# A change to a kernel

A Trainium2 kernel in raw Bass. Each change is traced through the code before it is run; then its result is given, and at the end why.

## The inputs

From the reference program:

~~~python
kernel_name = 'mk_decoder_preln_d1_seqx_r4_1d4873'
~~~

The reference program's inputs, by name, type and shape:

~~~text
x: float32 [8, 256, 256]
ctx_1024: float32 [8, 256, 256]
L0_attn_W_K: float32 [256, 256]
L0_attn_W_V: float32 [256, 256]
L0_attn_W1: float32 [64, 256]
L0_attn_W2: float32 [256, 64]
L0_attn_m1: float32 [64, 256]
L0_attn_m2: float32 [256, 64]
L0_xattn_Wq: float32 [256, 256]
L0_xattn_bq: float32 [256]
L0_xattn_Wk: float32 [256, 256]
L0_xattn_bk: float32 [256]
L0_xattn_Wv: float32 [256, 256]
L0_xattn_bv: float32 [256]
L0_ffn_Wqkv: float32 [6, 256, 3072]
L0_ffn_q_scale: float32 [6, 64]
L0_ffn_k_scale: float32 [6, 64]
L0_ffn_Wo: float32 [6, 1024, 256]
L0_ffn_ln_g: float32 [6, 256]
L0_ffn_ln_b: float32 [6, 256]
L0_ffn_W1: float32 [6, 256, 1364]
L0_ffn_b1: float32 [6, 1364]
L0_ffn_W2: float32 [6, 682, 256]
L0_ffn_b2: float32 [6, 256]
~~~

## The kernel

This version passes the check below. Parts that the changes do not touch are left out, as marked.

~~~python
import concourse.bass as bass
from concourse import mybir
from contextlib import ExitStack
FP32 = mybir.dt.float32
FP32R = mybir.dt.float32r
ALU = mybir.AluOpType
ACT = mybir.ActivationFunctionType
AXIS_X = mybir.AxisListType.X
P = 128
BATCH, TOKENS, DIM = 8, 256, 256
TILES = TOKENS // P
HALVES = DIM // P
MEMORY = 64
DEPTH, HEADS, HEAD_DIM, WINDOW = 6, 16, 64, 64
INNER = HEADS * HEAD_DIM
FFN = int(DIM * 4 * 2 / 3)
FFN_TILES = (FFN + P - 1) // P
FFN_REST = FFN - (FFN_TILES - 1) * P
# ... lines 19 to 23 left out
PAIRS = HEADS // 2
GROUPS = 2
GROUP_HEADS = HEADS // GROUPS
GROUP = GROUP_HEADS * HEAD_DIM
W1_COLS = 2 * FFN + FFN_TILES * P - FFN
BAND = TILES * P
# ... lines 30 to 32 left out
WIDE_FILLS = 7
WEIGHT_PIECES = (6, 6, 4, 3, 3, 3)
# ... lines 35 to 40 stand in the diff
    2: [("unit", 1, 3), ("rotate", 1, 2), ("turn", 1, 0)],
    3: [("rotate", 1, 3), ("project_out", 0), ("turn", 1, 1)],
# ... lines 43 to 49 left out
    11: [("value", 0), ("rotate", 0, 3), ("turn", 0, 1), ("unit", 0, 4), ("low", 0)],
    12: [("value", 1), ("down", 0), ("turn", 0, 2), ("low", 1)],
    13: [("value", 2), ("down", 1), ("turn", 0, 3), ("low", 2)],
# ... lines 53 to 64 stand in the diff
for _tick in range(HEADS):
    for _item in SCHEDULE[_tick]:
# ... lines 67 to 69 left out
def wait(eng, semaphore, value):
    if not isinstance(value, int) or value > 0:
        eng.wait_ge(semaphore, value)
def wait_apart(eng, semaphore, value, passed):
    eng.wait_ge(semaphore, value)
# ... lines 75 to 85 stand in the diff
        if isinstance(self.n, int) and HEADS * self.n + t - lag < 0:
            return None
        if not self.attend and t >= lag:
            return None
        return HEADS * self.n + t - lag
    def dense(self, t):
        for item in SCHEDULE[t]:
            kind = item[0]
            if kind in ("unit", "rotate", "turn"):
                if (self.late if item[1] else self.early):
                    yield item
            elif kind == "input":
                if self.early:
# ... lines 99 to 114 stand in the diff
                  switch="ffn", next_batch=1, ffn_batch=BATCH - 1))
    last = DEPTH - 1
    with eng.Fori(1, BATCH - 1) as b:
        slot(Slot(last * BATCH + b, last, next_batch=b + 1, ffn_batch=b - 1))
# ... lines 119 to 125 stand in the diff
        self.D = D
        self.qkv = two("w_qkv", [P, HALVES, 3, GROUPS, GROUP])
        self.out = two("w_out", [P, PAIRS, DIM])
        self.up = two("w_up", [P, HALVES, W1_COLS])
# ... lines 130 to 143 stand in the diff
        if blk < 2:
            return [[(s[:, k, c], self.qkv[0][:, k, c, blk, :], self.qkv[1][:, k, c, blk, :])] for k in range(HALVES) for c in range(3)]
        if blk == 2:
            return [[(s[:, k:k + 2], self.out[0][:, k:k + 2], self.out[1][:, k:k + 2])] for k in range(0, PAIRS, 2)]
        if blk < 5:
            pieces = []
            for a in range(0, FFN, 2 * P):
                b = min(a + 2 * P, FFN)
                at = FFN if blk == 3 else 0
                pieces.append([(s[:, :, a:b], self.up[0][:, :, at + a:at + b], self.up[1][:, :, at + a:at + b])])
            return pieces
# ... lines 155 to 188 stand in the diff
            return ctx.enter_context(nc.sbuf_tensor(name, shape, dt))
        def sem(name):
            return ctx.enter_context(nc.semaphore(name))
# ... lines 192 to 246 left out
        def _(sp):
            for k in range(QUAD):
                sp.dma_start(x[k][:], as_tiles(D["x"][k])).then_inc(x_in[0], 16)
            sp.dma_start(T["ident"][:], D["ident"]).then_inc(weights_in, 16)
            sp.dma_start(T["mask"][:], D["mask"]).then_inc(weights_in, 16)
            for dst, src in ((wk_mem, "mem_wk"), (w1t_mem, "mem_w1t"), (wq, "cross_wq"), (wk, "cross_wk"), (wv, "cross_wv")):
                sp.dma_start(dst[:], D[src].rearrange("(k p) n -> p k n", p=P)).then_inc(weights_in, 16)
            sp.dma_start(w2t_mem[:], D["mem_w2t"]).then_inc(weights_in, 16)
            sp.dma_start(bqk[:], D["cross_bqk"]).then_inc(weights_in, 16)
            sp.dma_start(bv[:], D["cross_bv"].broadcast_to([P, DIM])).then_inc(weights_in, 16)
            def load_context(k):
                sp.dma_start(ctxT[k % QUAD][:], D["ctxT"][k].rearrange("(k p) t -> p k t", p=P)).then_inc(ctx_in, 16)
            for k in range(QUAD):
                load_context(k)
# ... lines 261 to 273 stand in the diff
                    sp.dma_start(as_tiles(D["x2"][k]), x[k][:]).then_inc(x2_stored, 16)
                for j in range(QUAD):
                    k = i * QUAD + j
                    sp.wait_ge(normed, ln_index(i, 2, j) + 1)
                    sp.dma_start(as_tiles(D["y"][k]), y[j][:]).then_inc(y_stored, 16)
            sp.wait_ge(x2_stored, BATCH * 16)
            sp.wait_ge(y_stored, BATCH * 16)
# ... lines 281 to 355 left out
        def _(act):
            for i in range(QUADS):
                for j in range(QUAD):
# ... lines 359 to 365 stand in the diff
                for j in range(QUAD):
                    act.wait_ge(kv_ready, i * (2 * QUAD) + j + 1)
# ... lines 368 to 370 left out
                    last.then_inc(k_out, 1)
                for j in range(QUAD):
# ... lines 373 to 379 stand in the diff
                        act.wait_ge(y_stored, i * (16 * QUAD))
                    for m in range(HALVES):
                        last = act.activation(qT[j][:, m, :], bank[j][0][:, m, :], ACT.Identity, bias=bqk[:, m:m + 1])
                    last.then_inc(q_out, 1)
                for j in range(QUAD):
                    act.wait_ge(shift, i * QUAD + j + 1)
                    for t in range(TILES):
                        last = act.activation(pr[j][:, t, :], bank[j][1][:, t, :], ACT.Exp, bias=nb[j][:, t:t + 1],
# ... lines 388 to 394 stand in the diff
        @block.gpsimd
        def _(pool):
# ... lines 397 to 400 left out
            for i, s in LN_ORDER:
                for j in range(QUAD):
                    k = ln_index(i, s, j)
                    wait_apart(pool, moments, k + 1, passed)
                    pool.tensor_scalar(mv[j][:, :, 1], mv[j][:, :, 1], EPS, None, ALU.add).then_inc(pool_step, 1)
                    pool.wait_ge(pool_step, k + 2)
# ... lines 407 to 413 stand in the diff
            dve.tensor_copy(hidden_w[:], bank[0][1][:, :, 0:MEMORY]).then_inc(folded, 1)
# ... lines 415 to 434 left out
            for i in range(QUADS):
# ... lines 436 to 445 left out
                for j in range(QUAD):
# ... lines 447 to 450 left out
                    dve.tensor_scalar(nb[j][:], mx[j][:], -(DIM ** -0.5), None, ALU.mult).then_inc(shift, 1)
# ... lines 452 to 465 left out
def layers(nc, T, D, W):
    with ExitStack() as ctx:
        def sb(name, shape, dt=FP32):
            return ctx.enter_context(nc.sbuf_tensor(name, shape, dt))
        def sem(name):
            return ctx.enter_context(nc.semaphore(name))
        w_qkv, w_out, w_up, w_down = W.qkv, W.out, W.up, W.down
# ... lines 473 to 501 left out
        project = [ctx.enter_context(nc.psum_tensor(f"project{i}", [P, GROUP], FP32)) for i in range(2)]
        score = [ctx.enter_context(nc.psum_tensor(f"score{i}", [P, GROUP], FP32)) for i in range(2)]
        turned = ctx.enter_context(nc.psum_tensor("turned", [P, GROUP], FP32))
# ... lines 505 to 511 stand in the diff
        filled, act_read, dve_read = sem("filled"), sem("act_read"), sem("dve_read")
# ... lines 513 to 518 left out
        attn_projected, acc_read, shifted = sem("attn_projected"), sem("acc_read"), sem("shifted")
        ln_stated, ln_moments, ln_root, ln_done = sem("ln_stated"), sem("ln_moments"), sem("ln_root"), sem("ln_done")
        ln_floor = sem("ln_floor")
        wide_filled, wide_read = sem("wide_filled"), sem("wide_read")
        xn_high, xn_low = sem("xn_high"), sem("xn_low")
        h_high, h_low, h_used, res_ready = sem("h_high"), sem("h_low"), sem("h_used"), sem("res_ready")
# ... lines 525 to 532 left out
        def turn_fill(m, g, u):
# ... lines 534 to 544 stand in the diff
                wait(sp, parts_ready, layer * (BATCH * ROTATIONS))
                sp.dma_start(tables[:], D["rope"]).then_inc(tables_loaded, 16)
            def load_scales(layer):
                wait(sp, tables_built, layer)
                sp.dma_start(qk_scales[:], D["qk_scales"][layer].rearrange("(a b c) -> a b c", a=2, b=2).unsqueeze(0)
                             .broadcast_to([P, 2, 2, HEAD_DIM // 2])).then_inc(scales_loaded, 16)
            def load_mid(m, g):
                sp.wait_ge(act_read, unit_fill(m, g, 5))
                cols = slice(g * GROUP, (g + 1) * GROUP)
                sp.dma_start(v_mid[0:WINDOW, cols], v[WINDOW:P, 0, cols]).then_inc(mid_loaded, 16)
                sp.dma_start(v_mid[WINDOW:P, cols], v[0:WINDOW, 1, cols]).then_inc(mid_loaded, 16)
            def load_params(layer):
# ... lines 557 to 562 stand in the diff
                if s.early:
                    wait(sp, filled, n * FILLS + 2)
                    sp.dma_start(y_in[:], as_tiles(D["y"][s.next_batch])).then_inc(y_loaded, 16)
                if isinstance(n, int) and n == -1:
                    load_tables(0)
                    load_scales(0)
                    load_params(0)
# ... lines 570 to 575 stand in the diff
                    wait(sp, acc_read, f * 2 + 1 + 1)
                    if s.last:
                        sp.wait_ge(res_ready, f)
                    else:
                        wait(sp, xn_low, f + 1)
                    sp.dma_start(xn[1:SHIFT_WIDE + 1, :, P:DIM], res[0:SHIFT_WIDE, :, P:DIM]).then_inc(shifted, 16)
                    sp.dma_start(xn[SHIFT_WIDE + 1:P, :, P:DIM], res[SHIFT_WIDE:P - 1, :, P:DIM]).then_inc(shifted, 16)
                    sp.dma_start(xn[0:1, 1, P:DIM], res[P - 1:P, 0, P:DIM]).then_inc(shifted, 16)
# ... lines 584 to 610 stand in the diff
            PASSES = ((0, 0), (1, 0), (0, 1))
            def bank_free(x, m):
# ... lines 613 to 618 left out
                wait(pe, act_read, step * FILLS + y)
                if y <= DVE_READS:
                    wait(pe, dve_read, step * DVE_READS + y)
            def dense(s, item):
                n, kind = s.n, item[0]
# ... lines 624 to 632 left out
                elif kind == "unit":
                    g, u = item[1:]
# ... lines 635 to 641 stand in the diff
                    x = 2 + 10 * g + UNIT_AT[g][u]
# ... lines 643 to 648 left out
                elif kind == "turn":
# ... lines 650 to 655 left out
                    for p in range(4):
                        cols = slice(p * P, (p + 1) * P)
                        if u % 2:
                            last = pe.transpose(bank[:, cols], with_cos[:, u, cols], ident[:])
                        else:
                            pe.matmul(bank[:, cols], with_cos[:, u, cols], ident[:], start=True, stop=False, is_transpose=True)
                            last = pe.matmul(bank[:, cols], with_sin[:, u, cols], ident[:], start=False, stop=True, is_transpose=True)
                    last.then_inc(filled, 1)
# ... lines 664 to 670 stand in the diff
                        for a, w in PASSES:
                            last = pe.matmul(acc[:, t, :], oT[a][:, p, t * P:(t + 1) * P], w_out[w][:, p, :],
                                             start=(p == 0 and (a, w) == PASSES[0]), stop=(p == PAIRS - 1 and (a, w) == PASSES[-1]))
                    if t == TILES - 1:
                        last.then_inc(attn_projected, 1)
                elif kind == "norm_turn":
                    pe.wait_ge(ln_done, f + 1)
                    wait(pe, wide_read, f * WIDE_FILLS + 1)
# ... lines 679 to 681 left out
                    last.then_inc(wide_filled, 1)
                elif kind in ("gate", "value"):
# ... lines 684 to 691 stand in the diff
                        for h in range(HALVES):
                            for a, w in PASSES:
                                last = pe.matmul(wide[:, k, :], w_up[w][:, h, col:col + P], xnT[a][:, h, :],
                                                 start=(h == 0 and (a, w) == PASSES[0]), stop=(h == HALVES - 1 and (a, w) == PASSES[-1]))
                    last.then_inc(wide_filled, 1)
# ... lines 697 to 703 stand in the diff
                        j = 2 * i + k
                        rows = P if j < FFN_TILES - 1 else FFN_REST
# ... lines 706 to 710 left out
                    last.then_inc(h_used, 1)
            def pair_scores(s, t, H):
# ... lines 713 to 715 left out
                wait(pe, scores_masked, H)
                sides = [slice(HEAD_DIM * side, HEAD_DIM * side + HEAD_DIM) for side in range(2)]
                pe.sem_inc(passed, 1)
# ... lines 719 to 725 left out
            def turn_pair(t, H):
                pe.wait_ge(probs_scaled, H + 1)
                wait(pe, probsT_copied, H - 1)
# ... lines 729 to 733 left out
            def pair_mix(n, t, H, Q):
# ... lines 735 to 738 left out
                wait(pe, out_split, Q)
# ... lines 740 to 743 left out
                for o, cols, pT in sides:
                    pe.matmul(o[:, P:P + WINDOW], v_mid[:, cols], pT[:, P:P + WINDOW], start=True, stop=True)
                for o, cols, pT in sides:
# ... lines 747 to 752 stand in the diff
                        pair_scores(s, t, s.head(t, 0))
                    if t % 2 == 0 and s.head(t, 4) is not None:
                        pair_mix(s.n, (t - 4) % HEADS, s.head(t, 4), s.n * PAIRS + (t - 4) // 2)
                    if t % 2 == 1 and s.head(t, 2) is not None:
                        turn_pair((t - 2) % HEADS, s.head(t, 2))
                    for item in s.dense(t):
                        dense(s, item)
            pe.sem_inc(h_used, 1)
            run_slots(pe, slot)
        @block.scalar
        def _(act):
            def dense(s, item):
                n, kind = s.n, item[0]
                f = n - 1
                if kind == "input":
                    m = n + 1
                    for h in range(HALVES):
                        act.wait_ge(filled, m * FILLS + h + 1)
                        act.copy(xT[0][:, h, h:h + TOKENS], project[h][:, 0:TOKENS]).then_inc(act_read, 1)
                elif kind == "unit":
# ... lines 773 to 776 left out
                    if u < 4:
# ... lines 778 to 782 left out
                        act.copy(with_cos[:, u, :], bank[:]).then_inc(act_read, 1)
                    else:
                        wait(act, mixed, m * HEADS - HEADS + GROUP_HEADS * (g + 1) if not (isinstance(m, int) and m == 0) else 0)
                        act.copy(v[:, u - 4, g * GROUP:(g + 1) * GROUP], bank[:]).then_inc(act_read, 1)
                elif kind == "turn":
# ... lines 788 to 792 left out
                    dst = (kT if u % 2 else qT)[:, 4 * g:4 * g + 4, (u // 2) * P:(u // 2 + 1) * P]
                    act.copy(dst, bank[:].rearrange("p (a b) -> p a b", a=4)).then_inc(act_read, 1)
                elif kind == "norm_turn":
                    act.wait_ge(wide_filled, f * WIDE_FILLS + 1)
                    act.wait_ge(params_loaded, s.layer * 32 + 32)
                    at = 2 * FFN_TILES
# ... lines 799 to 804 left out
                elif kind == "gate":
                    i = item[1]
                    act.wait_ge(wide_filled, f * WIDE_FILLS + 2 + i)
                    if i == 0:
                        wait(act, h_low, f * 3 + 1)
# ... lines 810 to 814 left out
                elif kind == "value":
                    i = item[1]
                    act.wait_ge(wide_read, f * WIDE_FILLS + 5 + i + 1)
                    wait(act, h_used, f * 3 + i + 1)
                    if i < 2:
                        act.copy(hT[0][:], gates[:, 2 * i:2 * i + 2, :]).then_inc(h_high, 1)
                    else:
                        act.copy(hT[0][:, 0, :], gates[:, 4, :])
                        act.copy(hT[0][0:FFN_REST, 1, :], gates[0:FFN_REST, 5, :]).then_inc(h_high, 1)
            def slot(s):
                if isinstance(s.n, int) and s.n == -1:
                    act.wait_ge(cleared, 2)
                for t in range(HEADS):
                    H = s.head(t, 2)
                    if H is not None and t % 2 == 1:
                        act.wait_ge(probs_turned, H + 1)
                        wait(act, mixed, H - 1)
                        act.copy(probsT[:].rearrange("p a b -> p (a b)"), turned[:]).then_inc(probsT_copied, 2)
                    H = s.head(t, 4)
                    if H is not None and t % 2 == 0:
                        pair = ((t - 4) % HEADS) // 2
                        act.wait_ge(mixed, H + 2)
                        if pair == 0:
                            wait(act, attn_projected, s.n)
                        act.copy(oT[0][:, pair, :], mix[:, pair % 2, :]).then_inc(out_high, 1)
                    H = s.head(t, 0)
                    if H is not None:
                        act.wait_ge(scores_masked, H + 1)
                        for i in range(TILES):
                            cols = slice(i * P, (i + 1) * P)
                            last = act.activation(probs[:, t % 4, cols], probs[:, t % 4, cols], ACT.Exp,
                                                  bias=shift[:, t % 2, i:i + 1], scale=-1.0, accum_out=sums[:, t % 4, i:i + 1])
# ... lines 847 to 855 stand in the diff
            pool.memset(xn[0:1, 0, P:DIM], 0.0).then_inc(row_cleared, 1)
            for part in range(2):
                pool.memset(xT[part][:].bitcast(FP32), 0.0).then_inc(cleared, 1)
            def dense(s, item):
                n, kind = s.n, item[0]
                f = n - 1
                if kind == "rotate":
# ... lines 863 to 865 left out
                    if u % 2 == 0:
                        wait(pool, scores_masked, m * HEADS - HEADS + GROUP_HEADS * (g + 1) if not (isinstance(m, int) and m == 0) else 0)
# ... lines 868 to 884 left out
                elif kind == "norm_turn":
                    wait_apart(pool, xn_low, f + 1 + 1, passed)
                    if not s.last:
                        pool.memset(xn[0:1, 0, P:DIM], 0.0).then_inc(row_cleared, 1)
                    pool.wait_ge(params_loaded, s.layer * 32 + 32)
                    add = pool.tensor_tensor(res[:], res[:], b_down[:].unsqueeze(1).broadcast_to([P, TILES, DIM]), ALU.add)
                    if s.last:
                        add.then_inc(bias_added, 1)
                        pool.wait_ge(bias_added, s.ffn_batch + 1)
                        pool.wait_ge(x2_loaded, s.ffn_batch * 16 + 16)
                        add = pool.tensor_tensor(res[:], res[:], xn[:], ALU.add)
                        add.then_inc(x2_added, 1)
                        pool.wait_ge(x2_added, s.ffn_batch + 1)
                        pool.sem_inc(res_ready, 1)
                        pool.memset(xn[0:1, 0, P:DIM], 0.0).then_inc(row_cleared, 1)
                    else:
                        add.then_inc(res_ready, 1)
            def slot(s):
# ... lines 903 to 908 stand in the diff
            def build_tables(layer):
                dve.wait_ge(scales_loaded, layer * 16 + 16)
                dve.wait_ge(tables_loaded, layer * 16 + 16)
                for part in range(2):
                    scale = qk_scales[:, part].unsqueeze(1).broadcast_to([P, TILES, 2, HEAD_DIM // 2])
                    for k, sc in ((0, scale), (1, scale[:, :, ::-1, :])):
                        last = dve.tensor_tensor(tables[:, 2 * part + k].rearrange("p t (a b) -> p t a b", a=2),
                                                 tables[:, 2 * part + k].rearrange("p t (a b) -> p t a b", a=2), sc, ALU.mult)
                last.then_inc(tables_built, 1)
                dve.wait_ge(tables_built, layer + 1)
            def dense(s, item):
                n, kind = s.n, item[0]
                f = n - 1
                if kind == "input":
                    m = n + 1
                    for h in range(HALVES):
                        dve.wait_ge(act_read, m * FILLS + h + 1)
                        dve.tensor_tensor(xT[1][:, h, h:h + TOKENS], project[h][:, 0:TOKENS], xT[0][:, h, h:h + TOKENS].bitcast(FP32),
                                          ALU.subtract).then_inc(dve_read, 1)
                elif kind == "rotate":
# ... lines 929 to 935 left out
                    def table(k):
# ... lines 937 to 945 left out
                    dve.tensor_tensor(heads(with_cos[:, u, :]), heads(with_cos[:, u, :]), table(2 * c), ALU.mult).then_inc(parts_ready, 1)
# ... lines 947 to 984 left out
                elif kind == "low":
# ... lines 986 to 989 left out
                    else:
                        dve.tensor_tensor(hT[1][:, 0, :], gates[:, 4, :], hT[0][:, 0, :].bitcast(FP32), ALU.subtract)
                        dve.tensor_tensor(hT[1][0:FFN_REST, 1, :], gates[0:FFN_REST, 5, :], hT[0][0:FFN_REST, 1, :].bitcast(FP32),
                                          ALU.subtract).then_inc(h_low, 1)
                elif kind == "residual":
                    dve.wait_ge(h_used, f * 3 + 3 + 1)
                    dve.wait_ge(res_ready, f + 1)
                    dve.tensor_tensor(res[:], acc[:], res[:], ALU.add).then_inc(acc_read, 1)
            def slot(s):
                if isinstance(s.n, int) and s.n == -1:
                    build_tables(0)
                for t in range(HEADS):
                    h4 = (t - 1) % 4
                    before = s.head(t, 1)
                    if before is not None:
                        dve.wait_ge(exp_done, before + 1)
                        dve.reciprocal(inv_sums[:, h4, :], sums[:, h4, :]).then_inc(sums_inverted, 1)
                    H = s.head(t, 0)
                    if H is not None:
                        if t % GROUP_HEADS == 0:
                            dve.wait_ge(rotated, s.n * ROTATIONS + 4 * (t // GROUP_HEADS) + 4)
                        dve.wait_ge(scores_ready, H + 1)
                        wait(dve, probs_turned, H - 3)
                        dve.sem_inc(passed, 1)
                        for i, (a, b) in enumerate(((0, P), (P, BAND))):
                            last = dve.tensor_tensor_reduce(out=probs[:, t % 4, a:b], in0=score[t % 2][:, a:b], in1=mask[:, a:b],
                                                            scale=query_scale[:, i, t:t + 1], scalar=3e38, op0=ALU.add, op1=ALU.min,
                                                            accum_out=shift[:, t % 2, i:i + 1])
                        last.then_inc(scores_masked, 1)
                    if before is not None:
                        dve.wait_ge(sums_inverted, before + 1)
                        for i, (a, b) in enumerate(((0, P), (P, BAND))):
                            last = dve.tensor_scalar(probs[:, h4, a:b], probs[:, h4, a:b], inv_sums[:, h4, i:i + 1], None, ALU.mult)
                        last.then_inc(probs_scaled, 1)
                    if t % 2 == 0 and s.head(t, 4) is not None:
                        pair = ((t - 4) % HEADS) // 2
                        dve.wait_ge(out_high, s.n * PAIRS + (t - 4) // 2 + 1)
                        dve.tensor_tensor(oT[1][:, pair, :], mix[:, pair % 2, :], oT[0][:, pair, :].bitcast(FP32),
# ... lines 1028 to 1037 stand in the diff
def decoder_kernel(nc, D):
    with ExitStack() as ctx:
        T = {
            "ident": ctx.enter_context(nc.sbuf_tensor("ident", [P, P], FP32)),
            "mask": ctx.enter_context(nc.sbuf_tensor("mask", [P, BAND], FP32)),
            "half": ctx.enter_context(nc.sbuf_tensor("half", [P, GROUP_HEADS], FP32)),
        }
        W = Weights(nc, ctx, D)
# ... lines 1046 to 1068 left out
def kernel(**inputs):
# ... lines 1070 to 1072 left out
    a = {k: np.asarray(v) for k, v in inputs.items()}
    def columns(rows):
        tiles = (rows.shape[1] + P - 1) // P
# ... lines 1076 to 1081 stand in the diff
        "ctxT": a["ctx_1024"].transpose(0, 2, 1),
        "mem_wk": a["L0_attn_W_K"],
        "mem_w1t": a["L0_attn_W1"].T,
        "mem_w2t": a["L0_attn_W2"].T,
        "cross_wq": a["L0_xattn_Wq"],
        "cross_wk": a["L0_xattn_Wk"],
# ... lines 1088 to 1097 stand in the diff
        "qk_scales": np.concatenate([a["L0_ffn_q_scale"], a["L0_ffn_k_scale"]], axis=1),
    }
    arrays.update(shape_constants())
    arrays = {k: np.ascontiguousarray(v) for k, v in arrays.items()}
    nc = bacc.Bacc("TRN2", target_bir_lowering=False, num_devices=1)
# ... lines 1103 to 1108 stand in the diff
    r = run_bass_kernel_spmd(nc, [{f"in_{name}": v for name, v in arrays.items()}], core_ids=[0])
    return r.results[0]["out"]
~~~

## The check

Each version is built for the chip and then run in the instruction-level simulator with its race detector on. The run must end, and the outputs must be finite and agree with the reference within bounds. A version can fail by a data race, a semaphore race, a deadlock, NaN or inf, wrong values, a read of memory that it has not written, or a refusal by the build. The simulator fills memory that was never written with NaN and refuses most reads of bytes that still belong to an earlier tile.

## Change 1, to the kernel above

~~~diff
--- before.py
+++ after.py
@@ -35,6 +35,12 @@
 LAYER_PIECES = sum(WEIGHT_PIECES)
 PIECES_UPTO = [sum(WEIGHT_PIECES[:blk]) for blk in range(len(WEIGHT_PIECES) + 1)]
 WEIGHT_LOADS = (32, 64, 80, 112, 112, 144)
+LAYER_COLS = (HALVES * 3 * GROUP, HALVES * 3 * GROUP, PAIRS * DIM, HALVES * FFN, HALVES * FFN, FFN_TILES * DIM)
+COLS_UPTO = [sum(LAYER_COLS[:blk]) for blk in range(len(LAYER_COLS) + 1)]
+SLOT_CHUNKS, CHUNK_PIECES = 2, 2
+LAYER_CHUNKS = SLOT_CHUNKS * (BATCH - 2)
+CHUNK = COLS_UPTO[-1] // LAYER_CHUNKS
+PIECE = CHUNK // CHUNK_PIECES
 SCHEDULE = {
     0: [("unit", 1, 0)],
     1: [("rotate", 1, 0), ("unit", 1, 1), ("rotate", 1, 1), ("unit", 1, 2)],
@@ -53,12 +59,8 @@
     14: [("down", 2)],
     15: [("unit", 0, 5), ("residual",)],
 }
-SPLITS = {
-    "projections": {0: [(0, 0), (0, 1)], 3: [(0, 2), (0, 3)], 4: [(0, 4), (0, 5)],
-                    8: [(1, 0)], 9: [(1, 1)], 11: [(1, 2)], 12: [(1, 3)], 13: [(1, 4)], 14: [(1, 5)]},
-    "ffn": {7: [(2, 0), (2, 1)], 8: [(2, 2), (2, 3)], 11: [(3, 0), (3, 1)], 12: [(3, 2)], 13: [(4, 0), (4, 1)],
-            14: [(4, 2), (5, 0)], 15: [(5, 1), (5, 2)]},
-}
+SPLIT_HIGH = {3: [(0, 0), (0, 1)], 12: [(1, 0)], 13: [(1, 1)]}
+SPLIT_LOW = {4: [(0, 0), (0, 1)], 14: [(1, 0)], 15: [(1, 1)]}
 TABLES_TICK = 6
 SHIFT_WIDE = 112
 UNIT_AT, TRANSPOSE_AT = [{}, {}], [{}, {}]
@@ -75,11 +77,12 @@
     eng.sem_inc(passed, 1)
 class Slot:
     def __init__(self, n, layer=0, attend=True, ffn=True, late=True, early=True,
-                 late_layer=None, early_layer=None, switch=None, next_batch=None, ffn_batch=None):
+                 late_layer=None, early_layer=None, switch=None, next_batch=None, ffn_batch=None, chunk=None):
         self.n, self.layer, self.attend, self.ffn, self.late, self.early = n, layer, attend, ffn, late, early
         self.late_layer = layer if late_layer is None else late_layer
         self.early_layer = layer if early_layer is None else early_layer
         self.switch = switch
+        self.chunk = chunk
         self.last = isinstance(layer, int) and layer == DEPTH - 1
         self.next_batch, self.ffn_batch = next_batch, ffn_batch
     def head(self, t, lag):
@@ -99,16 +102,14 @@
                     yield item
             elif self.ffn:
                 yield item
-    def splits(self, t):
-        return SPLITS.get(self.switch, {}).get(t, [])
-def run_slots(eng, slot, before_layer=None):
+    def splits(self, table, t):
+        return table.get(t, []) if self.chunk is not None else []
+def run_slots(eng, slot):
     slot(Slot(-1, attend=False, ffn=False, late=False, next_batch=0))
     slot(Slot(0, ffn=False, next_batch=1))
     with eng.Fori(0, DEPTH - 1) as layer:
-        if before_layer:
-            before_layer(layer)
         with eng.Fori(1, BATCH - 1) as b:
-            slot(Slot(layer * BATCH + b, layer, next_batch=b + 1, ffn_batch=b - 1))
+            slot(Slot(layer * BATCH + b, layer, next_batch=b + 1, ffn_batch=b - 1, chunk=(b - 1) * SLOT_CHUNKS))
         slot(Slot(layer * BATCH + (BATCH - 1), layer, early_layer=layer + 1, switch="projections",
                   next_batch=0, ffn_batch=BATCH - 2))
         slot(Slot(layer * BATCH + BATCH, layer, late_layer=layer + 1, early_layer=layer + 1,
@@ -119,7 +120,7 @@
     slot(Slot(STEPS - 1, last, early=False, ffn_batch=BATCH - 2))
     slot(Slot(STEPS, last, attend=False, late=False, early=False, ffn_batch=BATCH - 1))
 class Weights:
-    STAGING = HALVES * 3 * GROUP
+    STAGING = (SLOT_CHUNKS + 1) * CHUNK
     def __init__(self, nc, ctx, D):
         def two(name, shape):
             return [ctx.enter_context(nc.sbuf_tensor(f"{name}{part}", shape, FP32R)) for part in range(2)]
@@ -130,14 +131,18 @@
         self.down = two("w_down", [P, FFN_TILES, DIM])
         self.staging = ctx.enter_context(nc.sbuf_tensor("staging", [P, self.STAGING], FP32))
         self.loaded, self.high, self.low = (ctx.enter_context(nc.semaphore(name)) for name in ("w_loaded", "w_high", "w_low"))
+        self.raw_loaded, self.chunk_high, self.chunk_low = (ctx.enter_context(nc.semaphore(name))
+                                                            for name in ("raw_loaded", "chunk_high", "chunk_low"))
+        self.chunk_stored = ctx.enter_context(nc.semaphore("chunk_stored"))
+        self.fetched = [ctx.enter_context(nc.semaphore(f"w_fetched{blk}")) for blk in range(len(LAYER_COLS))]
     def staged(self, blk):
         if blk < 2:
-            return self.staging[:].rearrange("p (k c n) -> p k c n", k=HALVES, c=3)
+            return self.staging[:, 0:HALVES * 3 * GROUP].rearrange("p (k c n) -> p k c n", k=HALVES, c=3)
         if blk == 2:
             return self.staging[:, 0:PAIRS * DIM].rearrange("p (k n) -> p k n", k=PAIRS)
         if blk == 5:
             return self.staging[:, 0:FFN_TILES * DIM].rearrange("p (k n) -> p k n", k=FFN_TILES)
-        at = 0 if blk == 3 else self.STAGING - HALVES * FFN
+        at = 0 if blk == 3 else HALVES * 3 * GROUP - HALVES * FFN
         return self.staging[:, at:at + HALVES * FFN].rearrange("p (k n) -> p k n", k=HALVES)
     def split_views(self, blk):
         s = self.staged(blk)
@@ -155,34 +160,73 @@
         pieces = [[(s[:, k:k + 2], self.down[0][:, k:k + 2], self.down[1][:, k:k + 2])] for k in (0, 2)]
         return pieces + [[(s[0:rows, k], self.down[0][0:rows, k], self.down[1][0:rows, k])
                           for k, rows in ((FFN_TILES - 2, P), (FFN_TILES - 1, FFN_REST))]]
-    def stage(self, sp, blk, layer):
+    def stage(self, sp, blk):
         if blk != 4:
-            wait(sp, self.low, layer * LAYER_PIECES + PIECES_UPTO[4 if blk == 5 else blk])
+            wait(sp, self.low, PIECES_UPTO[4 if blk == 5 else blk])
         dst = self.staged(blk)
         if blk < 2:
-            src = self.D["w_qkv"][layer].rearrange("(k p) (c g n) -> k p c g n", p=P, c=3, g=GROUPS)
+            src = self.D["w_qkv"].rearrange("(k p) (c g n) -> k p c g n", p=P, c=3, g=GROUPS)
             for k in range(HALVES):
                 sp.dma_start(dst[:, k], src[k, :, :, blk, :]).then_inc(self.loaded, 16)
         elif blk == 2:
-            sp.dma_start(dst, self.D["w_out"][layer].rearrange("(k p) n -> p k n", p=P)).then_inc(self.loaded, 16)
+            sp.dma_start(dst, self.D["w_out"].rearrange("(k p) n -> p k n", p=P)).then_inc(self.loaded, 16)
         elif blk < 5:
             cols = slice(FFN, 2 * FFN) if blk == 3 else slice(0, FFN)
-            sp.dma_start(dst, self.D["w_up"][layer][:, cols].rearrange("(k p) n -> p k n", p=P)).then_inc(self.loaded, 16)
+            sp.dma_start(dst, self.D["w_up"][:, cols].rearrange("(k p) n -> p k n", p=P)).then_inc(self.loaded, 16)
         else:
             full = (FFN_TILES - 1) * P
             sp.dma_start(dst[:, 0:FFN_TILES - 1],
-                         self.D["w_down"][layer][0:full, :].rearrange("(k p) n -> p k n", p=P)).then_inc(self.loaded, 16)
-            sp.dma_start(dst[0:FFN_REST, FFN_TILES - 1], self.D["w_down"][layer][full:FFN, :]).then_inc(self.loaded, 16)
-    def split_high(self, act, blk, piece, layer):
-        act.wait_ge(self.loaded, layer * WEIGHT_LOADS[-1] + WEIGHT_LOADS[blk])
+                         self.D["w_down"][0:full, :].rearrange("(k p) n -> p k n", p=P)).then_inc(self.loaded, 16)
+            sp.dma_start(dst[0:FFN_REST, FFN_TILES - 1], self.D["w_down"][full:FFN, :]).then_inc(self.loaded, 16)
+    def split_high(self, act, blk, piece):
+        act.wait_ge(self.loaded, WEIGHT_LOADS[blk])
         for raw, high, _ in self.split_views(blk)[piece]:
             last = act.copy(high, raw)
         last.then_inc(self.high, 1)
-    def split_low(self, dve, blk, piece, layer):
-        dve.wait_ge(self.high, layer * LAYER_PIECES + PIECES_UPTO[blk] + piece + 1)
+    def split_low(self, eng, blk, piece):
+        eng.wait_ge(self.high, PIECES_UPTO[blk] + piece + 1)
         for raw, high, low in self.split_views(blk)[piece]:
-            last = dve.tensor_tensor(low, raw, high.bitcast(FP32), ALU.subtract)
+            last = eng.tensor_tensor(low, raw, high.bitcast(FP32), ALU.subtract)
         last.then_inc(self.low, 1)
+    def chunk_views(self, h, piece=None):
+        a, b = (0, CHUNK) if piece is None else (piece * PIECE, (piece + 1) * PIECE)
+        return self.staging[:, h * CHUNK + a:h * CHUNK + b], self.staging[:, SLOT_CHUNKS * CHUNK + a:SLOT_CHUNKS * CHUNK + b]
+    def chunk_at(self, layer, chunk, h):
+        return layer * LAYER_CHUNKS + chunk + h
+    def load_chunk(self, sp, layer, chunk, h):
+        wait(sp, self.chunk_stored, self.chunk_at(layer, chunk, 0) * 32 + 1)
+        sp.dma_start(self.chunk_views(h)[0], self.D["w_next"][layer][:, chunk + h, :]).then_inc(self.raw_loaded, 16)
+    def chunk_split_high(self, act, layer, chunk, h, piece):
+        if piece == 0:
+            act.wait_ge(self.raw_loaded, self.chunk_at(layer, chunk, 0) * 16 + SLOT_CHUNKS * 16)
+            act.wait_ge(self.chunk_stored, self.chunk_at(layer, chunk, h) * 32 + 1)
+        raw, high = self.chunk_views(h, piece)
+        act.copy(high.bitcast(FP32R), raw).then_inc(self.chunk_high, 1)
+    def chunk_split_low(self, pool, layer, chunk, h, piece):
+        pool.wait_ge(self.chunk_high, self.chunk_at(layer, chunk, h) * CHUNK_PIECES + piece + 1)
+        raw, high = self.chunk_views(h, piece)
+        pool.tensor_tensor(raw.bitcast(FP32R), raw, high, ALU.subtract).then_inc(self.chunk_low, 1)
+    def store_chunk(self, sp, layer, chunk, h):
+        raw, high = self.chunk_views(h)
+        sp.wait_ge(self.chunk_high, self.chunk_at(layer, chunk, h) * CHUNK_PIECES + CHUNK_PIECES)
+        sp.dma_start(self.D["w_parts"][layer, 0][:, chunk + h, :], high).then_inc(self.chunk_stored, 16)
+        sp.wait_ge(self.chunk_low, self.chunk_at(layer, chunk, h) * CHUNK_PIECES + CHUNK_PIECES)
+        sp.dma_start(self.D["w_parts"][layer, 1][:, chunk + h, :], raw).then_inc(self.chunk_stored, 16)
+    def fetch(self, sp, blk, layer):
+        sp.wait_ge(self.chunk_stored, layer * (LAYER_CHUNKS * 32) + LAYER_CHUNKS * 32 + 1)
+        for part in range(2):
+            cols = self.D["w_parts"][layer, part].rearrange("p c n -> p (c n)")[:, COLS_UPTO[blk]:COLS_UPTO[blk + 1]]
+            if blk < 2:
+                dst = self.qkv[part][:, :, :, blk, :]
+                cols = cols.rearrange("p (k c n) -> p k c n", k=HALVES, c=3)
+            elif blk == 2:
+                dst, cols = self.out[part][:], cols.rearrange("p (k n) -> p k n", k=PAIRS)
+            elif blk < 5:
+                dst = self.up[part][:, :, FFN:2 * FFN] if blk == 3 else self.up[part][:, :, 0:FFN]
+                cols = cols.rearrange("p (k n) -> p k n", k=HALVES)
+            else:
+                dst, cols = self.down[part][:], cols.rearrange("p (k n) -> p k n", k=FFN_TILES)
+            sp.dma_start(dst.bitcast(FP32), cols).then_inc(self.fetched[blk], 16)
 def front(nc, T, D, W):
     with ExitStack() as ctx:
         def sb(name, shape, dt=FP32):
@@ -261,13 +305,13 @@
             for k in range(QUAD, BATCH):
                 sp.dma_start(x[k][:], as_tiles(D["x"][k])).then_inc(x_in[1], 16)
             for blk in range(len(WEIGHT_PIECES) - 1):
-                W.stage(sp, blk, 0)
+                W.stage(sp, blk)
             for i in range(QUADS):
                 if i > 0:
                     sp.wait_ge(kv_ready, i * (2 * QUAD))
                     for j in range(QUAD):
                         load_context(i * QUAD + j)
-                    W.stage(sp, len(WEIGHT_PIECES) - 1, 0)
+                    W.stage(sp, len(WEIGHT_PIECES) - 1)
                 for j in range(QUAD):
                     k = i * QUAD + j
                     sp.wait_ge(cross_added, k + 1)
@@ -359,7 +403,7 @@
                     act.wait_ge(turned, (i * 2 + 0) * QUAD + j + 1)
                     act.copy(xnT[j][:], bank[j][0][:]).then_inc(turned_out, 1)
                 for piece in range(WEIGHT_PIECES[3 * i]):
-                    W.split_high(act, 3 * i, piece, 0)
+                    W.split_high(act, 3 * i, piece)
                 for j in range(QUAD):
                     act.wait_ge(hid_ready, i * QUAD + j + 1)
                     act.activation(hidT[j][:], bank[j][1][0:MEMORY, 0, :], ACT.Gelu).then_inc(hid_act, 1)
@@ -373,7 +417,7 @@
                     act.wait_ge(turned, (i * 2 + 1) * QUAD + j + 1)
                     act.copy(xnT[j][:], bank[j][0][:]).then_inc(turned_out, 1)
                 for piece in range(WEIGHT_PIECES[1 + 3 * i]):
-                    W.split_high(act, 1 + 3 * i, piece, 0)
+                    W.split_high(act, 1 + 3 * i, piece)
                 for j in range(QUAD):
                     act.wait_ge(q_ready, i * QUAD + j + 1)
                     if i > 0:
@@ -388,7 +432,7 @@
                                               scale=DIM ** -0.5, accum_out=sm[j][:, t:t + 1])
                     last.then_inc(probs, 1)
                 for piece in range(WEIGHT_PIECES[2 + 3 * i]):
-                    W.split_high(act, 2 + 3 * i, piece, 0)
+                    W.split_high(act, 2 + 3 * i, piece)
                 for j in range(QUAD):
                     act.wait_ge(probs_turned, i * QUAD + j + 1)
                     act.copy(prT[j][:], bank[j][0][:]).then_inc(probs_out, 1)
@@ -407,7 +451,7 @@
                     pool.tensor_tensor(rstd[j][:], mv[j][:, :, 1], T["half"][:, 0:TILES], ALU.pow).then_inc(root, 1)
                 for blk in {(0, 0): (0,), (0, 1): (1, 2), (0, 2): (3,), (1, 1): (4, 5)}.get((i, s), ()):
                     for piece in range(WEIGHT_PIECES[blk]):
-                        W.split_low(pool, blk, piece, 0)
+                        W.split_low(pool, blk, piece)
         @block.vector
         def _(dve):
             dve.wait_ge(folded_ready, 1)
@@ -505,7 +549,7 @@
         mix = ctx.enter_context(nc.psum_tensor("mix", [P, 2, TOKENS], FP32))
         wide = ctx.enter_context(nc.psum_tensor("wide", [P, 2, TOKENS], FP32))
         acc = ctx.enter_context(nc.psum_tensor("acc", [P, TILES, DIM], FP32))
-        w_low = W.low
+        w_fetched = W.fetched
         params_loaded, scales_loaded, tables_built = sem("params_loaded"), sem("scales_loaded"), sem("tables_built")
         cleared, mid_loaded = sem("cleared"), sem("mid_loaded")
         y_loaded, res_loaded, y_stored = sem("y_loaded"), sem("res_loaded"), sem("y_stored")
@@ -534,11 +578,10 @@
             return m * FILLS + (2 + 10 * g + TRANSPOSE_AT[g][u])
         def rotation(m, g, u):
             return m * ROTATIONS + (4 * g + u + 1)
-        def last_use(blk, piece, layer):
+        def last_use(blk, layer):
             m = layer * BATCH
             return [(filled, m * FILLS - FILLS + (2 + UNIT_AT[0][5])), (filled, m * FILLS - FILLS + (12 + UNIT_AT[1][5])),
-                    (attn_projected, m), (wide_filled, m * WIDE_FILLS - WIDE_FILLS + 2 + piece),
-                    (wide_filled, m * WIDE_FILLS - WIDE_FILLS + 5 + piece), (h_used, m * 3 - 3 + piece + 1 + 1)][blk]
+                    (attn_projected, m), (wide_filled, m * WIDE_FILLS), (wide_filled, m * WIDE_FILLS), (h_used, m * 3 + 1)][blk]
         @block.sync
         def _(sp):
             def load_tables(layer):
@@ -557,6 +600,9 @@
                 wait(sp, acc_read, layer * (2 * BATCH) + 1)
                 sp.dma_start(params[:], D["params"][layer]).then_inc(params_loaded, 16)
                 sp.dma_start(b_down[:], D["b_down"][layer].unsqueeze(0).broadcast_to([P, DIM])).then_inc(params_loaded, 16)
+            def fetch(blk, layer):
+                sp.wait_ge(*last_use(blk, layer + 1))
+                W.fetch(sp, blk, layer)
             def slot(s):
                 n = s.n
                 f = n - 1
@@ -570,6 +616,12 @@
                 if s.ffn:
                     wait(sp, y_stored, f * 16 + 1)
                     sp.dma_start(res[:], as_tiles(D["y"][s.ffn_batch])).then_inc(res_loaded, 16)
+                if s.chunk is not None:
+                    for h in range(SLOT_CHUNKS):
+                        W.load_chunk(sp, s.layer, s.chunk, h)
+                if s.switch == "projections":
+                    fetch(0, s.layer)
+                    load_scales(s.layer + 1)
                 if s.switch == "projections":
                     load_tables(s.layer + 1)
                 if s.ffn:
@@ -584,27 +636,32 @@
                 if s.late:
                     load_mid(n, 1)
                 if s.switch == "projections":
-                    W.stage(sp, 1, s.layer + 1)
-                    W.stage(sp, 2, s.layer + 1)
+                    fetch(1, s.layer)
                 if s.switch == "ffn":
-                    W.stage(sp, 3, s.layer + 1)
-                    W.stage(sp, 4, s.layer + 1)
-                    W.stage(sp, 5, s.layer + 1)
+                    fetch(2, s.layer)
+                if s.chunk is not None:
+                    W.store_chunk(sp, s.layer, s.chunk, 0)
+                if s.switch == "ffn":
+                    fetch(3, s.layer)
+                    fetch(4, s.layer)
                 if s.ffn and s.last:
                     sp.wait_ge(xn_low, f + 1 + 1)
                     sp.dma_start(xn[:], as_tiles(D["x2"][s.ffn_batch])).then_inc(x2_loaded, 16)
                 if s.early:
                     load_mid(n + 1, 0)
+                if s.chunk is not None:
+                    W.store_chunk(sp, s.layer, s.chunk, 1)
                 if s.ffn:
                     wait(sp, acc_read, f * 2 + 2 + 1)
                     sp.dma_start(as_tiles(D["out" if s.last else "y"][s.ffn_batch]), res[:]).then_inc(y_stored, 16)
                 if s.switch == "ffn":
+                    fetch(5, s.layer)
                     load_params(s.layer + 1)
-            def before_layer(layer):
-                W.stage(sp, 0, layer + 1)
-                load_scales(layer + 1)
             sp.sem_inc(y_stored, 1)
-            run_slots(sp, slot, before_layer)
+            sp.sem_inc(W.chunk_stored, 1)
+            for blk in range(len(LAYER_COLS)):
+                sp.sem_inc(W.fetched[blk], 1)
+            run_slots(sp, slot)
             sp.wait_ge(y_stored, STEPS * 16 + 1)
         @block.tensor
         def _(pe):
@@ -635,7 +692,7 @@
                     m = n if g else n + 1
                     c, t = (u % 2, u // 2) if u < 4 else (2, u - 4)
                     if u == 0:
-                        pe.wait_ge(w_low, (s.late_layer if g else s.early_layer) * LAYER_PIECES + PIECES_UPTO[g + 1])
+                        pe.wait_ge(w_fetched[g], (s.late_layer if g else s.early_layer) * 32 + 1)
                         if g == 0:
                             pe.wait_ge(act_read, m * FILLS + 2)
                             pe.wait_ge(dve_read, m * DVE_READS + 2)
@@ -664,7 +721,7 @@
                 elif kind == "project_out":
                     t = item[1]
                     if t == 0:
-                        pe.wait_ge(w_low, s.layer * LAYER_PIECES + PIECES_UPTO[3])
+                        pe.wait_ge(w_fetched[2], s.layer * 32 + 1)
                         pe.wait_ge(out_split, f * PAIRS + PAIRS)
                         wait(pe, acc_read, f * 2 + 1)
                     for p in range(PAIRS):
@@ -684,8 +741,10 @@
                     i = item[1]
                     x = 2 + i if kind == "gate" else 5 + i
                     if x == 2:
-                        pe.wait_ge(w_low, s.layer * LAYER_PIECES + PIECES_UPTO[5])
+                        pe.wait_ge(w_fetched[3], s.layer * 32 + 1)
                         pe.wait_ge(xn_low, f + 1 + 1)
+                    elif x == 5:
+                        pe.wait_ge(w_fetched[4], s.layer * 32 + 1)
                     pe.wait_ge(wide_read, f * WIDE_FILLS + x - 1 + 1)
                     for k in range(2):
                         col = (2 * i + k) * P + (FFN if kind == "gate" else 0)
@@ -697,7 +756,7 @@
                 elif kind == "down":
                     i = item[1]
                     if i == 0:
-                        pe.wait_ge(w_low, s.layer * LAYER_PIECES + PIECES_UPTO[6])
+                        pe.wait_ge(w_fetched[5], s.layer * 32 + 1)
                         pe.wait_ge(acc_read, f * 2 + 1 + 1)
                     pe.wait_ge(h_low, f * 3 + i + 1 + 1)
                     for k in range(2):
@@ -747,6 +806,7 @@
                     pe.matmul(o[:, P + WINDOW:TOKENS], v[:, 1, cols], pT[:, P + WINDOW:TOKENS], start=True, stop=True).then_inc(mixed, 1)
             def slot(s):
                 if isinstance(s.n, int) and s.n == -1:
+                    pe.wait_ge(W.low, LAYER_PIECES)
                     pe.wait_ge(cleared, 2)
                 for t in range(HEADS):
                     if t % 2 == 0 and s.head(t, 0) is not None:
@@ -847,9 +907,8 @@
                         last.then_inc(exp_done, 1)
                     for item in s.dense(t):
                         dense(s, item)
-                    for blk, piece in s.splits(t):
-                        act.wait_ge(*last_use(blk, piece, s.layer + 1))
-                        W.split_high(act, blk, piece, s.layer + 1)
+                    for h, piece in s.splits(SPLIT_HIGH, t):
+                        W.chunk_split_high(act, s.layer, s.chunk, h, piece)
             run_slots(act, slot)
         @block.gpsimd
         def _(pool):
@@ -903,6 +962,8 @@
                 for t in range(HEADS):
                     for item in s.dense(t):
                         dense(s, item)
+                    for h, piece in s.splits(SPLIT_LOW, t):
+                        W.chunk_split_low(pool, s.layer, s.chunk, h, piece)
             run_slots(pool, slot)
         @block.vector
         def _(dve):
@@ -1028,10 +1089,6 @@
                                           ALU.subtract).then_inc(out_split, 1)
                     for item in s.dense(t):
                         dense(s, item)
-                    for blk, piece in s.splits(t):
-                        W.split_low(dve, blk, piece, s.layer + 1)
-                    if s.switch == "projections" and t == TABLES_TICK:
-                        build_tables(s.layer + 1)
             for semaphore in (acc_read, xn_low, wide_read, h_low):
                 dve.sem_inc(semaphore, 1)
             run_slots(dve, slot)
@@ -1076,6 +1133,15 @@
         padded = np.zeros((rows.shape[0], tiles * P), rows.dtype)
         padded[:, :rows.shape[1]] = rows
         return padded.reshape(rows.shape[0], tiles, P).transpose(0, 2, 1)
+    def next_weights(qkv, out, up, down):
+        layers = len(qkv)
+        qkv = qkv.reshape(layers, HALVES, P, 3, GROUPS, GROUP).transpose(0, 2, 4, 1, 3, 5).reshape(layers, P, COLS_UPTO[2])
+        out = out.reshape(layers, PAIRS, P, DIM).transpose(0, 2, 1, 3).reshape(layers, P, LAYER_COLS[2])
+        up = up.reshape(layers, HALVES, P, 2, FFN).transpose(0, 2, 3, 1, 4)[:, :, ::-1].reshape(layers, P, 2 * HALVES * FFN)
+        padded = np.zeros((layers, FFN_TILES * P, DIM), down.dtype)
+        padded[:, :FFN] = down
+        down = padded.reshape(layers, FFN_TILES, P, DIM).transpose(0, 2, 1, 3).reshape(layers, P, LAYER_COLS[5])
+        return np.concatenate([qkv, out, up, down], axis=2).reshape(layers, P, LAYER_CHUNKS, CHUNK)
     b1 = a["L0_ffn_b1"]
     arrays = {
         "x": a["x"],
@@ -1088,10 +1154,11 @@
         "cross_wv": a["L0_xattn_Wv"],
         "cross_bqk": np.concatenate([columns(a["L0_xattn_bq"][None])[0], columns(a["L0_xattn_bk"][None])[0]], axis=1),
         "cross_bv": a["L0_xattn_bv"][None],
-        "w_qkv": a["L0_ffn_Wqkv"],
-        "w_out": a["L0_ffn_Wo"],
-        "w_up": a["L0_ffn_W1"],
-        "w_down": a["L0_ffn_W2"],
+        "w_qkv": a["L0_ffn_Wqkv"][0],
+        "w_out": a["L0_ffn_Wo"][0],
+        "w_up": a["L0_ffn_W1"][0],
+        "w_down": a["L0_ffn_W2"][0],
+        "w_next": next_weights(a["L0_ffn_Wqkv"][1:], a["L0_ffn_Wo"][1:], a["L0_ffn_W1"][1:], a["L0_ffn_W2"][1:]),
         "b_down": a["L0_ffn_b2"],
         "params": np.concatenate([columns(b1[:, :FFN]), columns(b1[:, FFN:]), columns(a["L0_ffn_ln_g"]),
                                   columns(a["L0_ffn_ln_b"])], axis=2),
@@ -1103,6 +1170,7 @@
     D = {name: nc.dram_tensor(f"in_{name}", v.shape, mybir.dt.from_np(v.dtype), kind="ExternalInput").ap()
          for name, v in arrays.items()}
     D["out"] = nc.dram_tensor("out", (BATCH, TOKENS, DIM), FP32, kind="ExternalOutput").ap()
+    D["w_parts"] = nc.dram_tensor("w_parts_scratch", (DEPTH - 1, 2, P, LAYER_CHUNKS, CHUNK), FP32, kind="Internal").ap()
     for name in ("x2", "y"):
         D[name] = nc.dram_tensor(f"{name}_scratch", (BATCH, TOKENS, DIM), FP32, kind="Internal").ap()
     decoder_kernel(nc, D)
~~~

### Trace

1. The diff, hunk by hunk.
   - Constants: adds LAYER_COLS, COLS_UPTO, SLOT_CHUNKS, CHUNK_PIECES, LAYER_CHUNKS, CHUNK and PIECE. SPLITS becomes SPLIT_HIGH and SPLIT_LOW. TABLES_TICK stays.
   - Slot and run_slots: adds `chunk`; `before_layer` is gone.
   - Weights: staging is resized, with new semaphores raw_loaded, chunk_high, chunk_low, chunk_stored and fetched[6]. `stage` and the splits serve layer 0 only. New methods load, split, store and fetch chunks through DRAM.
   - front: calls lose the layer argument.
   - last_use: becomes per block.
   - sync slot: chunk loads, stores and fetches are added. load_scales moves to the projections slot.
   - tensor: waits move from w_low to w_fetched; one wait on W.low is added at the start.
   - scalar and gpsimd: chunk splits are added.
   - vector slot: the weight splits and the `build_tables(s.layer + 1)` call are removed.
   - Host: next_weights, the layer-0 slices and the w_parts scratch are added.

2. Chunk arithmetic. FFN = 682, FFN_TILES = 6, FFN_REST = 42. LAYER_COLS = 3072, 3072, 2048, 1364, 1364, 1536, with sum 12456. LAYER_CHUNKS = 2*6 = 12, CHUNK = 1038 and PIECE = 519, all exact. STAGING = 3114 floats against 3072 before, so 168 bytes more per partition. `Fori(1, BATCH - 1)` gives b = 1..6 and chunk = 0, 2, .., 10, so chunk + h ends at 11. The sizes agree.

3. Does next_weights match fetch? The qkv transpose gives p, group, half, c, n, and block g takes 3072 columns viewed as (k c n), which matches. The up halves are reversed, so block 3 is columns FFN..2*FFN, matching `FFN:2 * FFN`. Down is zero-padded in its last tile, so the DMA of all 128 partitions reads defined data. The layout closes.

4. Can staging be overwritten too early? First trip, layer 0 chunk 0: load_chunk waits chunk_stored >= 1, supplied by the sem_inc. Splits need raw_loaded >= 32, the full count of both loads. The high copy for h = 0 needs chunk_stored >= 1; for h = 1 it needs 33, both stores of h = 0 in full. The next slot's loads wait 65. Last chunk, h = 1: 11*32 + 1 = 353. No later DMA on the semaphore can be issued to fill these counts early, because the next store needs a high split behind the wait. The semaphore count closes. The front's use of staging ends with W.low, on which the tensor queue waits for LAYER_PIECES = 25. Whether the first chunk load is ordered behind it follows from y work depending on the tensor engine before slot n = 1.

5. Is the pool's in-place low split safe beside the store? Pool waits chunk_high per piece, and the low store waits chunk_low = all pieces. High is stored after both high pieces, and pool only reads it. Operands are SBUF, legal for GpSimd. Closed.

6. Does fetch see complete parts and idle weights? Layer 0 waits chunk_stored >= 385 = 12*32 + 1, every store. last_use(0, 1) has m = 8: filled through batch 7's last g = 0 unit. Blocks 3 and 4 wait wide_filled >= 56, eight batches of seven; block 5 waits h_used >= 25. In the ffn slot f = 7 those events come by ticks 13 and 14, while fetched[5] is used in the next slot. Consumers wait layer*32 + 1, the full count for two DMAs per layer. Closed for slot order.

7. Now the rope tables. Question: who rescales them for layers 1 and later? The printed build_tables waits `scales_loaded` and `tables_loaded`, multiplies `tables` in place and increments tables_built. Its callers were `build_tables(0)` in slot n = -1 and `if s.switch == "projections" and t == TABLES_TICK: build_tables(s.layer + 1)`. The second is deleted by the vector hunk, whose counts (10 lines to 6) show no replacement; TABLES_TICK has no remaining printed use.

8. What still writes the tables? In the projections slot of layer 0 (n = 7), sync runs `load_scales(1)`, which waits tables_built >= 1 and passes, then `load_tables(1)`, which waits parts_ready >= BATCH*ROTATIONS, the end of batch 7's rotations, and issues `sp.dma_start(tables[:], D["rope"]).then_inc(tables_loaded, 16)`. The write-after-read side is ordered.

9. What orders that DMA with the next read? In the same slot DVE reaches early rotate items (g = 0 of batch 8; tick 11 prints `("rotate", 0, 3)`) and executes `... table(2 * c), ALU.mult`, reading `tables`. The wait on tables_loaded >= 32 lived in build_tables(1), removed with the call. Could the weight fetch order it? The rotated unit waits fetched[0], whose DMA is issued before the tables DMA on sync. The Trainium skill's DMA page says completion is not FIFO per issuing engine and that only the full semaphore count shows a DMA's data landed, and the fetch's count is that of the earlier DMA, so this gives nothing. Lines 929 to 935 are left out, but they are unchanged and previously had build_tables ahead on the same queue as the printed wait for the load. On the printed lines, the DMA write and DVE read are unordered.

10. Further on, the same deletion gives a second failure. At layer 1's projections slot, load_scales(2) waits tables_built >= 2, while only build_tables(0) has incremented it, to 1. Sync would stop there for ever, and later weight fetches with it. Also layer 1's tables would hold raw rope without q/k scales. Both come after the read in step 9: the sync block is a whole layer later, n = 15 against n = 7.

11. Tensor's gate waits: value items wait fetched[4] at x == 5 only, and queue order carries it to later value pieces. Scalar's added splits at ticks 3, 12 and 13 sit after dense work and wait only for earlier pool ticks 4 and sync stores. No cycle is seen there.

12. Weighing: the chunk pipeline's counts hold. The removed build_tables call takes the only printed tables_loaded wait for layers 1 and up. On the printed lines, the unordered DMA write of `tables` against the DVE rotation is met at the end of layer 0; the certain sync hang on tables_built comes one layer later, and wrong scaling would show only at the output. The forecast is a data race first, with deadlock the main alternative if an unseen wait guards the rotation.

Verdict before the run: it fails with a data race (chance of passing: 3 in 100).

### Result

The version deadlocked.

~~~text
DeadlockException: Deadlock detected!
simulate(): machine quiescent with 9 timeline(s) still parked — deadlock:
  The program has branches, so an instruction said to be still to come may never run.
  Core 0: SP is stuck at I-10005 (FusedRegOps, just before kernel.py:592): tables_built (Sem149) is 1 and must be >= 2. Everything found on this core that adds to it has run; DVE I-7757 (TensorTensor, kernel.py:976) is the last in program order.
  Core 0: DVE is stuck at I-8619 (EventSemaphore, just before kernel.py:1017): shifted (Sem177) is 672 and must be >= 720. SP I-1356 (DMACopy, kernel.py:633) adds 16 on each pass of its loop, and SP is stuck in that loop at I-10005; 17 more instructions would add to it.
  Core 0: ACT is stuck at I-6248 (Activation, kernel.py:905): scores_masked (Sem166) is 247 and must be >= 248. DVE I-10216 (ISA, kernel.py:1076) adds 1 on each pass of its loop, and DVE is stuck in that loop at I-8619; 79 more instructions would add to it.
  Core 0: PL is stuck at I-7457 (EventSemaphore, just before kernel.py:941): ln_moments (Sem179) is 14 and must be >= 15. DVE I-8214 (BNStatsAggregate, kernel.py:1022) adds 1 on each pass of its loop, and DVE is stuck in that loop at I-8619; 5 more instructions would add to it.
  Core 0: PE is stuck at I-3169 (RegisterAlu, just before kernel.py:703): dve_read (Sem157) is 32 and must be >= 34. DVE I-8222 (TensorTensor, kernel.py:987) adds 1 on each
~~~

## Trying a fix

Step 10 found this fault: SP waits in `load_scales(2)` for tables_built (Sem149) >= 2, but only `build_tables(0)` ran, leaving 1. The other shown timelines wait behind SP; the message is cut. The repair restores the deleted DVE call, which also rescales each later layer's tables.

~~~diff
--- before.py
+++ after.py
@@ -1090,4 +1090,6 @@
                     for item in s.dense(t):
                         dense(s, item)
+                    if s.switch == "projections" and t == TABLES_TICK:
+                        build_tables(s.layer + 1)
             for semaphore in (acc_read, xn_low, wide_read, h_low):
                 dve.sem_inc(semaphore, 1)
~~~

Each projections slot now adds one to tables_built, so `load_scales(layer + 1)` finds its count. Both loads are issued before DVE needs them: `fetch(0)` waits for earlier slots, and `load_tables` for late rotations that tick 3 ends, before `TABLES_TICK`. The wait on `tables_loaded` comes back with the call. The remaining risk is a race or wrong value in later layers that the stop hid; the chunk counts and fetch layout show none. Chance of passing: 89 in 100.

The patched version passed the check.

The run confirms that the restored call ends the deadlock and that the check found no fault behind it; the patched version was not run on a chip. The patch cures the fault: the increment comes from the work that the wait stands for. It takes back one deleted call, in its old place, and keeps the chunk pipeline. The run does not test the restored `tables_loaded` wait alone.

## Why change 1 failed

A wait whose threshold grows with the layer needs increments that keep pace with it. Before the change, the call at `TABLES_TICK` in each "projections" slot raised the count before the next layer's `load_scales` asked for it. A chip would be harmed too: by the code a semaphore that nothing increments again stays short, and the Trainium skill's page on hangs lists an unsatisfiable wait as a cause.

The trace in hindsight. Step 10 found the deadlock exactly, and step 12 went wrong in ranking it below the race of step 9. That race rested on there being no wait in the unprinted lines, while the hang needs only the printed counts and is certain on every schedule.

The race of step 9, `load_tables(1)` against the rotation's read of `tables`, is not in the printed part of the message. Whether an unprinted wait or the detector's rules account for that is not shown. The patched version has the printed wait again: its `build_tables` waits for `tables_loaded` before it rescales. It also rescales the tables, so the raw-rope fault of step 10 is gone too.

Step 11 is loose: scalar's splits for h = 0 wait for the previous slot's h = 1 stores, whose low parts come from pool ticks 14 and 15, not tick 4. Step 10 is loose too in placing both faults after the read of step 9: the rotation of batch 8 in slot n = 7 already belongs to layer 1, so that read itself would take unscaled tables, and only the hang comes later.

To carry over. When a change deletes a call that increments a semaphore, count the remaining increments against every wait on that semaphore. A wait whose threshold grows with the loop index may pass at first and hang later. A reached wait that no increment can meet is a sure hang, so rank it above a race that rests on lines not seen.
